# A change to a kernel

A Trainium2 kernel in Tile for eight cores. Each change is traced through the code before it is run; then its result is given, and at the end why.

## The reference

~~~python
import numpy as np
import jax
import jax.numpy as jnp
def _softmax(x, axis=-1):
    return jax.nn.softmax(x, axis=axis)
def _gelu(x):
    return jax.nn.gelu(x, approximate=True)
def _silu(x):
    return jax.nn.silu(x)
def _sigmoid(x):
    return jax.nn.sigmoid(x)
def _layernorm(x, axis=-1, eps=1e-05):
    m = jnp.mean(x, axis=axis, keepdims=True)
    v = jnp.var(x, axis=axis, keepdims=True)
    return (x - m) / jnp.sqrt(v + eps)
def _scatter_add(tgt, idx, src, axis=0):
    return tgt.at[idx].add(src)
def _segment_sum(src, seg, n):
    return jax.ops.segment_sum(src, seg, n)
kernel_name = 'mk_flamingo_gated_d1_seqx_r4_7d5304'
def setup_float32(seed: int=0):
    np.random.seed(seed)
    _w = jnp.asarray
    def _rec_inputs():
        import jax
        import jax.numpy as jnp
        _rk = jax.random.key(0)
        x = -0.0002928 + 1 * jax.random.normal(jax.random.fold_in(_rk, 1), (16, 128, 256), jnp.float32)
        _lenS = 128 - jax.random.randint(jax.random.fold_in(_rk, 7), (16,), 0, max(1, 128 // 4) + 1, jnp.int32)
        _lenS2 = 128 - jax.random.randint(jax.random.fold_in(_rk, 8), (16,), 0, max(1, 128 // 4) + 1, jnp.int32)
        _ctx_1024P = jax.random.normal(jax.random.fold_in(_rk, 11), (16, 16, 256), jnp.float32)
        _ctx_1024c = jax.random.dirichlet(jax.random.fold_in(_rk, 511), 0.3 * jnp.ones((16,), jnp.float32), (16, 128))
        _ctx_1024t = jnp.einsum('bsk,bkd->bsd', _ctx_1024c, _ctx_1024P)
        _ctx_1024t = _ctx_1024t * jax.lax.rsqrt(jnp.mean(jnp.square(_ctx_1024t)) + 1e-12) * 0.953939
        ctx_1024 = -1.39393e-06 + 0.999914 * (_ctx_1024t + 0.3 * jax.random.normal(jax.random.fold_in(_rk, 611), (16, 128, 256), jnp.float32))
        _g = jax.random.normal(jax.random.fold_in(_rk, 9001), (2, 1), jnp.float32)
        _g = jnp.sign(_g) * jnp.maximum(jnp.abs(_g), 1.0) + (_g == 0) * 1.0
        g_xattn = _g[0]
        g_ffn = _g[1]
        return (x, ctx_1024, g_xattn, g_ffn)
    x, ctx_1024, g_xattn, g_ffn = _rec_inputs()
    def _L0_xattn_setup():
        import jax, jax.numpy as jnp
        import numpy as np
        NUM_HEADS = 16
        key = jax.random.key(0)
        ks = jax.random.split(key, 8)
        B, S, E = (2, 512, 256)
        std = 0.02
        return {'q': jax.random.normal(ks[0], (B, S, E), dtype=jnp.float32), 'k': jax.random.normal(ks[1], (B, S, E), dtype=jnp.float32), 'v': jax.random.normal(ks[2], (B, S, E), dtype=jnp.float32), 'Wq': jax.random.normal(ks[3], (E, E), dtype=jnp.float32) * std, 'Wk': jax.random.normal(ks[4], (E, E), dtype=jnp.float32) * std, 'Wv': jax.random.normal(ks[5], (E, E), dtype=jnp.float32) * std, 'Wo': jax.random.normal(ks[6], (E, E), dtype=jnp.float32) * std, 'bo': jnp.zeros((E,), dtype=jnp.float32)}
    _L0_xattn_all = _L0_xattn_setup()
    _L0_xattn_in = {k: v for k, v in _L0_xattn_all.items() if k in ('Wq', 'Wk', 'Wv', 'Wo', 'bo')}
    del _L0_xattn_all
    def _L0_ffn_setup():
        import jax, jax.numpy as jnp
        import numpy as np
        DM = 256
        NEXPERTS = 32
        EXPERTSETS = 4
        EXPERTSIZE = 32
        BATCH, SEQ = (4, 512)
        key = jax.random.key(0)
        k0, k1, k2, k3 = jax.random.split(key, 4)
        scale = 0.02
        x = jax.random.normal(k0, (BATCH, SEQ, DM), jnp.float32)
        controller = jax.random.normal(k1, (DM, NEXPERTS, EXPERTSETS), jnp.float32) * scale
        f1 = jax.random.normal(k2, (DM, NEXPERTS, EXPERTSETS, EXPERTSIZE), jnp.float32) * scale
        bias = jnp.zeros((NEXPERTS, EXPERTSETS, EXPERTSIZE), jnp.float32)
        f2 = jax.random.normal(k3, (NEXPERTS, EXPERTSETS, EXPERTSIZE, DM), jnp.float32) * scale
        return {'x': x, 'controller': controller, 'f1': f1, 'bias': bias, 'f2': f2}
    _L0_ffn_all = _L0_ffn_setup()
    _L0_ffn_in = {k: v for k, v in _L0_ffn_all.items() if k in ('controller', 'f1', 'bias', 'f2')}
    del _L0_ffn_all
    return {'x': x, 'ctx_1024': ctx_1024, 'g_xattn': g_xattn, 'g_ffn': g_ffn, 'L0_xattn_Wq': _L0_xattn_in['Wq'], 'L0_xattn_Wk': _L0_xattn_in['Wk'], 'L0_xattn_Wv': _L0_xattn_in['Wv'], 'L0_xattn_Wo': _L0_xattn_in['Wo'], 'L0_xattn_bo': _L0_xattn_in['bo'], 'L0_ffn_controller': _L0_ffn_in['controller'], 'L0_ffn_f1': _L0_ffn_in['f1'], 'L0_ffn_bias': _L0_ffn_in['bias'], 'L0_ffn_f2': _L0_ffn_in['f2']}
def reference_float32(x, ctx_1024, g_xattn, g_ffn, L0_xattn_Wq, L0_xattn_Wk, L0_xattn_Wv, L0_xattn_Wo, L0_xattn_bo, L0_ffn_controller, L0_ffn_f1, L0_ffn_bias, L0_ffn_f2):
    import jax
    import jax.numpy as jnp
    def _L0_xattn_ref(q, k, v, Wq, Wk, Wv, Wo, bo):
        import jax, jax.numpy as jnp
        import numpy as np
        NUM_HEADS = 16
        B, S, E = q.shape
        H = NUM_HEADS
        D = E // H
        Q = (q @ Wq.T).reshape(B, S, H, D).transpose(0, 2, 1, 3)
        K = (k @ Wk.T).reshape(B, S, H, D).transpose(0, 2, 1, 3)
        V = (v @ Wv.T).reshape(B, S, H, D).transpose(0, 2, 1, 3)
        scores = jnp.einsum('bhsd,bhtd->bhst', Q, K)
        causal = jnp.tril(jnp.ones((S, S), dtype=bool))
        scores = jnp.where(causal, scores, -jnp.inf)
        scores = scores / np.sqrt(D).astype(np.float32)
        attn = jax.nn.softmax(scores, axis=-1)
        out = jnp.einsum('bhst,bhtd->bhsd', attn, V)
        out = out.transpose(0, 2, 1, 3).reshape(B, S, E)
        return out @ Wo.T + bo
    def _L0_ffn_ref(x, controller, f1, bias, f2):
        import jax, jax.numpy as jnp
        import numpy as np
        DM = 256
        NEXPERTS = 32
        EXPERTSETS = 4
        EXPERTSIZE = 32
        BATCH, SEQ = (4, 512)
        B, L, d = x.shape
        t = controller.shape[1]
        g = L // t
        grouped = x.reshape(B, g, t, d)
        logits = jnp.einsum('bgtd,des->bgtes', grouped, controller)
        tie = jnp.linspace(0.0, 1e-06, t, dtype=logits.dtype).reshape(t, 1, 1)
        logits = logits + tie
        perm = (logits == jnp.max(logits, axis=-3, keepdims=True)).astype(x.dtype)
        perm = jax.lax.stop_gradient(perm)
        dispatched = jnp.einsum('bgtd,bgtes->bgesd', grouped, perm)
        inner = jax.nn.relu(jnp.einsum('bgesd,desf->bgesf', dispatched, f1) + bias)
        intermediate = jnp.einsum('bgesf,esfd->bgesd', inner, f2)
        out = jnp.einsum('bgesd,bgtes->bgtd', intermediate, perm)
        return out.reshape(B, L, d)
    x = x + jnp.tanh(g_xattn[0]) * _L0_xattn_ref(_layernorm(x, axis=-1), ctx_1024, ctx_1024, L0_xattn_Wq, L0_xattn_Wk, L0_xattn_Wv, L0_xattn_Wo, L0_xattn_bo)
    x = x + jnp.tanh(g_ffn[0]) * _L0_ffn_ref(_layernorm(x, axis=-1), L0_ffn_controller, L0_ffn_f1, L0_ffn_bias, L0_ffn_f2)
    return x
_drawn_inputs = setup_float32
def setup_float32(seed=0):
    import zlib
    import numpy as np
    out = dict(_drawn_inputs(seed))
    spreads = {'L0_xattn_bo': (0.0, 0.1), 'L0_ffn_bias': (0.0, 0.553)}
    factors = {'L0_xattn_Wq': 8.0, 'L0_xattn_Wk': 8.0}
    for name, (base, spread) in spreads.items():
        noise = np.random.default_rng([zlib.crc32(name.encode()), seed]).standard_normal(out[name].shape)
        drawn = base * np.exp(spread * noise) if base else spread * noise
        out[name] = jnp.asarray(drawn.astype(out[name].dtype))
    for name, factor in factors.items():
        out[name] = (out[name] * factor).astype(out[name].dtype)
    return out
def setup_inputs():
    return {k: jnp.asarray(v).astype(jnp.bfloat16) for k, v in setup_float32(0).items()}
def reference(**inputs):
    out = reference_float32(**{k: v.astype(jnp.float32) for k, v in inputs.items()})
    return jax.tree.map(lambda v: v.astype(jnp.bfloat16), out)
~~~

## The kernel

This version passes the check below.

~~~python
from contextlib import ExitStack
import ml_dtypes
import numpy as np
from concourse import bass, mybir
from concourse.libnrt import get_dma_mask_from_physical, logical_to_physical_core_id
BF = mybir.dt.bfloat16
F32 = mybir.dt.float32
ALU = mybir.AluOpType
ACTF = mybir.ActivationFunctionType
AX = mybir.AxisListType
NEG = -1e30
def input_shard_spec():
    a = ("core_a", "core_b", "hbm")
    return {"x": (a, None, None), "ctx_1024": (a, None, None)}
def _consts():
    p = np.arange(128)
    q = np.arange(128)
    c2 = {}
    es_of = (p // 32) * 8 + (p % 32) % 8
    rep = np.zeros((128, 4, 128))
    for s in range(4):
        rep[s * 32 + es_of, s, p] = 1.0
    c2["rep"] = rep.reshape(128, 512)
    c2["gx"] = (((p % 32) // 8)[:, None] == (q // 32)[None, :]).astype(np.float32)
    t3 = np.zeros((128, 32), np.float32)
    rest = np.linspace(0.0, 1e-6, 32, dtype=np.float32)
    for k in range(3):
        part = rest.astype(ml_dtypes.bfloat16).astype(np.float32)
        t3[k] = part
        rest = rest - part
    c2["tie"] = t3
    return c2
def _pack(c):
    offs, o = {}, 0
    for k in c:
        offs[k] = (o, o + c[k].shape[1])
        o += c[k].shape[1]
    return np.concatenate(list(c.values()), axis=1).astype(np.float32).astype(ml_dtypes.bfloat16), offs, o
def kernel(tc, ins, outs):
    nc = tc.nc
    out = outs[0]
    c2 = _consts()
    a2, o2, n2 = _pack(c2)
    d2 = nc.inline_tensor(a2, name="cst2")
    with ExitStack() as es:
        sb = es.enter_context(tc.sbuf_pool(name="sb", bufs=1))
        wk = es.enter_context(tc.sbuf_pool(name="wk", bufs=2))
        ps = es.enter_context(tc.psum_pool(name="ps", bufs=2))
        es.enter_context(tc.manual_schedule())
        def pt(tag, shape, dt=F32):
            return ps.tile(shape, dt, name=f"p{tag}", tag=tag, bufs=2)
        x_sb = sb.tile([128, 2, 256], BF, name="x_sb")
        ctx_sb = sb.tile([128, 2, 256], BF, name="ctx_sb")
        wn = {k: sb.tile([128, 2, 256], BF, name=f"{k}_n") for k in ("Wq", "Wk")}
        wT = {k: sb.tile([128, 2, 256], BF, name=f"{k}_T") for k in ("Wv", "Wo")}
        cs2 = sb.tile([128, n2], BF, name="cs2")
        ctl = sb.tile([128, 2, 128], BF, name="ctl")
        bnp = sb.tile([128, 128], BF, name="bnp")
        g2 = sb.tile([128, 2], BF, name="g2")
        bop = sb.tile([128, 256], BF, name="bop")
        f1 = sb.tile([128, 2, 4096], BF, name="f1_sb")
        f2 = sb.tile([128, 32, 256], BF, name="f2_sb")
        dma = nc.sync.dma_start
        warm = sb.tile([128, 512], BF, name="warm")
        nc.vector.memset(warm[:], 0.0)
        nc.vector.memset(bnp[:], 0.0)
        nc.vector.memset(bop[:], 0.0)
        def wload(k):
            dma(out=wn[k][:], in_=ins[f"L0_xattn_{k}"][:, :].rearrange("(a p) d -> p a d", p=128))
        nc.scalar.preload_act_table_set("natural_log_exp_and_others")
        dma(out=x_sb[:, 0, :], in_=ins["x"][0, :, :])
        wload("Wk")
        dma(out=x_sb[:, 1, :], in_=ins["x"][1, :, :])
        dma(out=ctx_sb[:], in_=ins["ctx_1024"][:, :, :].rearrange("b t d -> t b d"))
        wload("Wq")
        for k in ("Wv", "Wo"):
            nc.sync.dma_start_transpose(out=wT[k][:], in_=ins[f"L0_xattn_{k}"][:, :])
        dma(out=g2[:, 0:1], in_=ins["g_xattn"][:].unsqueeze(0).to_broadcast([128, 1]))
        dma(out=g2[:, 1:2], in_=ins["g_ffn"][:].unsqueeze(0).to_broadcast([128, 1]))
        dma(out=bnp[0:32, :], in_=ins["L0_ffn_bias"][:, :, :].rearrange("e s f -> (e s f)").rearrange("(b p) -> b p", p=128))
        dma(out=bop[0:1, :], in_=ins["L0_xattn_bo"][:].unsqueeze(0))
        dma(out=cs2[:], in_=d2[:, :])
        dma(out=ctl[:], in_=ins["L0_ffn_controller"][:, :, :].rearrange("(a p) e s -> p a (e s)", p=128))
        f1r = ins["L0_ffn_f1"][:, :, :, :].rearrange("(a p) e s f -> p a (e s f)", p=128)
        f2r = ins["L0_ffn_f2"][:, :, :, :].rearrange("e s f d -> (e s f) d").rearrange("(b p) d -> p b d", p=128)
        for h in range(2):
            dma(out=f1[:, :, 2048 * h : 2048 * h + 2048], in_=f1r[:, :, 2048 * h : 2048 * h + 2048])
        for h in range(4):
            dma(out=f2[:, 8 * h : 8 * h + 8, :], in_=f2r[:, 8 * h : 8 * h + 8, :])
        def C(k):
            a, b = o2[k]
            return cs2[:, a:b]
        W4 = {}
        for k in ("Wk", "Wq"):
            W4[k] = sb.tile([128, 2, 16, 32], BF, name=f"{k}_4")
            nc.vector.memset(W4[k][:, :, :, 16:32], 0.0)
        epst = sb.tile([128, 1], F32, name="epst")
        nc.gpsimd.memset(epst[:], 1e-5)
        ones = sb.tile([128, 128], BF, name="ones")
        nc.gpsimd.memset(ones[:], 1.0)
        ident_t = sb.tile([128, 128], BF, name="ident")
        nc.gpsimd.affine_select(
            out=ident_t[:], in_=ones[:], pattern=[[-1, 128]], compare_op=ALU.is_equal, fill=0.0, base=0, channel_multiplier=1
        )
        ident = ident_t[:]
        mqk = sb.tile([128, 128], BF, name="mqk")
        nc.gpsimd.affine_select(
            out=mqk[:], in_=warm[:, 0:128], pattern=[[-1, 128]], compare_op=ALU.is_ge, fill=NEG, base=0, channel_multiplier=1
        )
        mkq = sb.tile([128, 128], BF, name="mkq")
        nc.gpsimd.affine_select(
            out=mkq[:], in_=warm[:, 0:128], pattern=[[1, 128]], compare_op=ALU.is_ge, fill=NEG, base=0, channel_multiplier=-1
        )
        nmx, ibd, pmX = [], [], []
        for n in ("nmx0", "nmx1"):
            t = sb.tile([128, 4, 128], BF, name=n)
            nc.gpsimd.memset(t[:], 0.0)
            nmx.append(t)
        vaug = sb.tile([128, 2, 16, 17], BF, name="vaug")
        nc.gpsimd.memset(vaug[:, :, :, 16:17], 1.0)
        every = [sb.tile([128, 8, 256], BF, name=f"every{b}") for b in range(2)]
        onesrow = sb.tile([128, 1], F32, name="onesrow")
        nc.vector.tensor_reduce(out=onesrow[:], in_=ident_t[:, 16::32], axis=AX.X, op=ALU.max)
        def ln_stats(src):
            st = wk.tile([128, 6], F32, name="st")
            nc.vector.bn_stats(out=st[:], in_=src)
            mv = wk.tile([128, 2], F32, name="mv")
            nc.vector.bn_aggr(out=mv[:], in_=st[:])
            return mv
        def ln_rstd(mv):
            ve = wk.tile([128, 1], F32, name="ve")
            nc.scalar.activation(out=ve[:], in_=mv[:, 1:2], func=ACTF.Ln, bias=epst[:])
            rs = wk.tile([128, 1], F32, name="rs")
            nc.scalar.activation(out=rs[:], in_=ve[:], func=ACTF.Exp, scale=-0.5)
            return mv, rs
        def ln_norm(src, dst, mv, rs):
            nc.vector.tensor_scalar(
                out=dst, in0=src, scalar1=mv[:, 0:1], scalar2=rs[:], op0=ALU.subtract, op1=ALU.mult
            )
        T = {}
        causal = {"S": mqk, "ST": mkq}
        def fill(tag, n, cols=512):
            w = pt(tag, [128, 512])
            for _ in range(n):
                nc.tensor.matmul(out=w[:, 0:cols], lhsT=warm[:, 0:128], rhs=warm[:, 0:cols], start=True, stop=True, skip_group_check=True)
        def masks(key, b, slots, tag):
            for i in slots:
                T[key, b, i] = pt(tag, [128, 4, 128])
                nc.tensor.matmul(
                    out=T[key, b, i][:],
                    lhsT=ident,
                    rhs=causal[key][:].unsqueeze(1).to_broadcast([128, 4, 128]),
                    start=True,
                    stop=False,
                    skip_group_check=True,
                )
        xln = sb.tile([128, 2, 256], BF, name="xln")
        kT = [sb.tile([128, 4, 128], BF, name=f"kT{b}") for b in range(2)]
        qT = [sb.tile([128, 4, 128], BF, name=f"qT{b}") for b in range(2)]
        xT = [sb.tile([128, 2, 128], BF, name=f"xT{b}") for b in range(2)]
        ctxT = [sb.tile([128, 2, 128], BF, name=f"ctxT{b}") for b in range(2)]
        copy = {"act": nc.scalar.copy, "dve": nc.vector.tensor_copy}
        def wtrans(k, tag):
            for ch in range(2):
                tp = pt(tag, [128, 256], BF)
                for et in range(2):
                    nc.tensor.transpose(
                        out=tp[:, et * 128 : et * 128 + 128], in_=wn[k][:, et, ch * 128 : ch * 128 + 128], identity=ident
                    )
                copy["dve" if ch else "act"](out=W4[k][:, ch, :, 0:16], in_=tp[:].rearrange("p (g r) -> p g r", r=16))
        def trans(dst, src, tag, eng):
            tp = pt(tag, [128, 2, 128], BF)
            for ch in range(2):
                nc.tensor.transpose(out=tp[:, ch, :], in_=src[:, ch * 128 : ch * 128 + 128], identity=ident)
            copy[eng](out=dst[:], in_=tp[:])
        def proj(k, src, vs, tag):
            p = pt(tag, [128, len(vs), 128])
            for n, v in enumerate(vs):
                for ch in range(2):
                    nc.tensor.matmul(
                        out=p[:, n, :],
                        lhsT=W4[k][:, ch, 4 * v : 4 * v + 4, :].rearrange("p g r -> p (g r)"),
                        rhs=src[:, ch, :],
                        start=ch == 0,
                        stop=ch == 1,
                        skip_group_check=True,
                    )
            return p
        def kproj(b, vs, tag, eng):
            p = proj("Wk", ctxT[b], vs, tag)
            o = kT[b][:, vs[0] : vs[-1] + 1, :]
            if eng == "act":
                nc.scalar.activation(out=o, in_=p[:], func=ACTF.Identity, bias=onesrow[:])
            else:
                nc.vector.tensor_scalar(out=o, in0=p[:], scalar1=onesrow[:], scalar2=None, op0=ALU.add)
        def qproj(b, vs, tag, eng):
            p = proj("Wq", xT[b], vs, tag)
            copy[eng](out=qT[b][:, vs[0] : vs[-1] + 1, :], in_=p[:])
        def vproj(b):
            p = pt("m", [128, 256])
            for ch in range(2):
                nc.tensor.matmul(out=p[:], lhsT=ctxT[b][:, ch, :], rhs=wT["Wv"][:, ch, :], start=ch == 0, stop=ch == 1)
            nc.scalar.copy(out=vaug[:, b, :, 0:16], in_=p[:].rearrange("p (h d) -> p h d", h=16))
        def scores(b, slots, vs=(0, 1, 2, 3)):
            for v in vs:
                for i in slots:
                    r = slice(32 * i, 32 * i + 17)
                    nc.tensor.matmul(
                        out=T["S", b, i][:, v, :], lhsT=qT[b][r, v, :], rhs=kT[b][r, v, :], start=False, stop=True, skip_group_check=True
                    )
        def rowmax(b, i):
            nc.vector.tensor_reduce(out=nmx[b][:, :, 32 * i + 16], in_=T["S", b, i][:], axis=AX.X, op=ALU.max, negate=True)
        qT2 = [sb.tile([128, 4, 128], BF, name=f"qTm{b}") for b in range(2)]
        def addmax0(b):
            T["am", b] = pt("m", [128, 4, 128])
            nc.tensor.matmul(out=T["am", b][:], lhsT=ident, rhs=qT[b][:], start=True, stop=False, skip_group_check=True)
        def addmax(b, eng):
            p = T["am", b]
            for v in range(4):
                nc.tensor.matmul(out=p[:, v, :], lhsT=nmx[b][:, v, :], rhs=ident, start=False, stop=True, skip_group_check=True)
            copy[eng](out=qT2[b][:], in_=p[:])
        def scoresT(b, slots, bare=None):
            for i in slots:
                if ("ST", b, i) not in T:
                    T["ST", b, i] = pt(bare, [128, 4, 128])
                    T["bare", b, i] = True
            for v in range(4):
                for i in slots:
                    r = slice(32 * i, 32 * i + 17)
                    nc.tensor.matmul(
                        out=T["ST", b, i][:, v, :], lhsT=kT[b][r, v, :], rhs=qT2[b][r, v, :], start=("bare", b, i) in T, stop=True, skip_group_check=True
                    )
        def expo(b, i):
            pT = wk.tile([128, 4, 128], BF, name="pT", bufs=8)
            nc.scalar.activation(out=pT[:], in_=T["ST", b, i][:], func=ACTF.Exp, scale=0.25)
            if ("bare", b, i) in T:
                pm = wk.tile([128, 4, 128], BF, name="pm", bufs=4)
                nc.gpsimd.affine_select(
                    out=pm[:], in_=pT[:], pattern=[[0, 4], [1, 128]], compare_op=ALU.is_ge, fill=0.0, base=0, channel_multiplier=-1
                )
                pT = pm
            T["p", b, i] = pT
        def pv(b, slots):
            if ("po", b) not in T:
                T["po", b] = pt("m", [128, 16, 17])
            for i in slots:
                for v in range(4):
                    h = 4 * v + i
                    nc.tensor.matmul(
                        out=T["po", b][:, h, :], lhsT=T["p", b, i][:, v, :], rhs=vaug[:, b, h, :], start=True, stop=True, skip_group_check=True
                    )
        def o_norm(b):
            po = T["po", b]
            rec = wk.tile([128, 16], F32, name="rec")
            nc.vector.reciprocal(out=rec[:], in_=po[:, :, 16])
            on = wk.tile([128, 16, 16], BF, name="on")
            nc.vector.tensor_tensor(
                out=on[:], in0=po[:, :, 0:16], in1=rec[:].unsqueeze(2).to_broadcast([128, 16, 16]), op=ALU.mult
            )
            T["on", b] = on[:].rearrange("p h d -> p (h d)")
        def o_trans(b, eng):
            tp = pt("C", [128, 2, 128], BF)
            for ch in range(2):
                nc.tensor.transpose(out=tp[:, ch, :], in_=T["on", b][:, ch * 128 : ch * 128 + 128], identity=ident)
            oT = wk.tile([128, 2, 128], BF, name="oT")
            copy[eng](out=oT[:], in_=tp[:])
            T["oT", b] = oT
        def o_bias(b):
            p = pt("C", [128, 256])
            nc.tensor.matmul(out=p[:], lhsT=ones[:], rhs=bop[:], start=True, stop=False, skip_group_check=True)
            T["wo", b] = p
        def o_proj(b):
            for ch in range(2):
                nc.tensor.matmul(
                    out=T["wo", b][:], lhsT=T["oT", b][:, ch, :], rhs=wT["Wo"][:, ch, :], start=False, stop=ch == 1, skip_group_check=True
                )
        def f_x1(b):
            x1 = wk.tile([128, 256], F32, name="x1")
            nc.vector.scalar_tensor_tensor(
                out=x1[:], in0=T["wo", b][:], scalar=tg[:, 0:1], in1=x_sb[:, b, :], op0=ALU.mult, op1=ALU.add
            )
            T["x1", b] = x1
        ob = sb.tile([128, 2, 256], BF, name="ob")
        dT = sb.tile([128, 2, 2, 2, 4, 64], BF, name="dT")
        def f_stats(b):
            T["mv", b] = ln_stats(T["x1", b][:])
        def f_rstd(b):
            T["mv", b] = ln_rstd(T["mv", b])
        def f_norm(b):
            xl = wk.tile([128, 256], BF, name="xl")
            ln_norm(T["x1", b][:], xl[:], *T["mv", b])
            T["xl", b] = xl
        def f_xlT(b):
            tp = pt("A", [128, 2, 128], BF)
            for ch in range(2):
                nc.tensor.transpose(out=tp[:, ch, :], in_=T["xl", b][:, ch * 128 : ch * 128 + 128], identity=ident)
            xlT = wk.tile([128, 2, 128], BF, name="xlT")
            nc.scalar.copy(out=xlT[:], in_=tp[:])
            T["xlT", b] = xlT
        def f_tie(b):
            pl = pt("m", [128, 4, 32])
            nc.tensor.matmul(
                out=pl[:], lhsT=ones[:], rhs=C("tie").unsqueeze(1).to_broadcast([128, 4, 32]), start=True, stop=False, skip_group_check=True
            )
            T["pl", b] = pl
        def f_logits(b):
            for ch in range(2):
                nc.tensor.matmul(
                    out=T["pl", b][:], lhsT=ctl[:, ch, :], rhs=T["xlT", b][:, ch, :], start=False, stop=ch == 1, skip_group_check=True
                )
        def f_mx(b):
            T["mx", b] = wk.tile([128, 4], F32, name="mx")
            nc.vector.tensor_reduce(out=T["mx", b][:], in_=T["pl", b][:], axis=AX.X, op=ALU.max)
        def f_eq(b):
            pl, mx = T["pl", b], T["mx", b]
            pm = pmX[b][:].rearrange("p g t -> p (g t)")
            diag = bass.AP(tensor=pm.tensor, offset=pm.offset, ap=[list(pm.ap[0]), [160, 4], [1, 32]])
            nc.vector.tensor_tensor(out=diag, in0=pl[:], in1=mx[:].unsqueeze(2).to_broadcast([128, 4, 32]), op=ALU.is_equal)
            T["diag", b] = diag
        def f_perm(b):
            pbd = wk.tile([128, 4, 128], BF, name="pbd")
            tp = pt("A", [128, 4, 128], BF)
            for g in range(4):
                nc.tensor.transpose(out=tp[:, g, :], in_=pmX[b][:, g, :], identity=ident)
            nc.vector.tensor_copy(out=pbd[:], in_=tp[:])
            T["pbd", b] = pbd
        def f_dispatch(b, hf):
            for ch in range(2):
                T["pd", hf, ch] = pt("AB"[ch], [128, 4, 64])
                nc.tensor.matmul(
                    out=T["pd", hf, ch][:],
                    lhsT=T["xl", b][:, ch * 128 : ch * 128 + 128],
                    rhs=T["pbd", b][:, :, hf * 64 : hf * 64 + 64],
                    start=True,
                    stop=True,
                    skip_group_check=True,
                )
        def f_dT(b, hf):
            for ch in range(2):
                copy["act" if ch == 0 else "dve"](out=dT[:, hf, ch, b, :, :], in_=T["pd", hf, ch][:])
        def f_rep(b):
            px = pt("m", [128, 4, 128])
            rep = C("rep").rearrange("p (s r) -> p s r", s=4)
            for s in range(4):
                nc.tensor.matmul(out=px[:, s, :], lhsT=rep[:, s, :], rhs=T["diag", b], start=True, stop=True, skip_group_check=True)
            T["px", b] = px
        def f_pX(b):
            pc = wk.tile([128, 4, 128], BF, name="pc")
            nc.scalar.copy(out=pc[:], in_=T["px", b][:])
            pX = wk.tile([128, 4, 128], BF, name="pX")
            nc.gpsimd.tensor_tensor(out=pX[:], in0=pc[:], in1=C("gx").unsqueeze(1).to_broadcast([128, 4, 128]), op=ALU.mult)
            T["pX", b] = pX
        def f_bias():
            for hf in range(2):
                T["pi", hf] = pt("C", [128, 2, 16, 16])
                nc.tensor.matmul(
                    out=T["pi", hf][:],
                    lhsT=bnp[:],
                    rhs=BMc[:, 16 * hf : 16 * hf + 16, :].unsqueeze(1).to_broadcast([128, 2, 16, 16]),
                    start=True,
                    stop=False,
                    skip_group_check=True,
                )
        def f_inner(b, hf, kks):
            for kk in kks:
                k = 16 * hf + kk
                for ch in range(2):
                    nc.tensor.matmul(
                        out=T["pi", hf][:, b, kk, :].rearrange("p (g e) -> p g e", g=4),
                        lhsT=f1[:, ch, k * 128 : k * 128 + 128],
                        rhs=dT[:, hf, ch, b, :, kk * 4 : kk * 4 + 4],
                        start=False,
                        stop=ch == 1,
                        skip_group_check=True,
                    )
        def f_relu(b, hf):
            t = ibd[b][:, 8 * hf : 8 * hf + 8, :, :]
            piv = T["pi", hf][:, b, :, :].rearrange("p (a two) (g e) -> p a two g e", two=2, g=4)
            for par in range(2):
                o = t[:, :, par, :].rearrange("p a (g e) -> p a g e", g=4)[:, :, :, 4 * par : 4 * par + 4]
                nc.scalar.activation(out=o, in_=piv[:, :, par, :, :], func=ACTF.Relu)
        def f_second(b, sets):
            t = ibd[b]
            if ("it", b) not in T:
                T["it", b] = wk.tile([128, 4, 256], BF, name="it")
            it = T["it", b]
            for s in sets:
                p2 = pt("AB"[s % 2], [128, 256])
                for par in range(2):
                    for j in range(4):
                        a = s * 4 + j
                        nc.tensor.matmul(
                            out=p2[32 * j : 32 * j + 32, :],
                            lhsT=t[:, a, par, :],
                            rhs=f2[:, 2 * a + par, :],
                            start=par == 0,
                            stop=par == 1,
                            skip_group_check=True,
                            tile_position=(0, 32 * j),
                        )
                copy["dve" if s % 2 == 0 else "act"](out=it[:, s, :], in_=p2[:])
        def f_comb(b, sets, first=False, last=False):
            if first:
                T["pf", b] = pt("m", [128, 256])
            for s in sets:
                nc.tensor.matmul(
                    out=T["pf", b][:],
                    lhsT=T["pX", b][:, s, :],
                    rhs=T["it", b][:, s, :],
                    start=first and s == sets[0],
                    stop=last and s == sets[-1],
                    skip_group_check=True,
                )
        def f_out(b):
            nc.vector.scalar_tensor_tensor(
                out=ob[:, b, :], in0=T["pf", b][:], scalar=tg[:, 1:2], in1=T["x1", b][:], op0=ALU.mult, op1=ALU.add
            )
        outv = out[:, :, :].rearrange("(r b) t d -> b t r d", b=2)
        def send(b, n):
            for arm in tc.SwitchCoreId([mybir.EngineType.Pool, mybir.EngineType.SP], n=512):
                rank = arm.logical % 8
                parity = arm.node_id_4 & 1
                first = arm.logical - rank
                phys = [logical_to_physical_core_id(first + r, parity, trn_type="TRN2") for r in range(8)]
                assert phys[rank] == int(arm) % 128 and {p // 8 for p in phys} == {phys[0] // 8}
                masks_to_0 = [get_dma_mask_from_physical(p, phys[0]) for p in phys]
                if rank == 0:
                    nc.sync.dma_start(out=outv[b][:, 0, :], in_=ob[:, b, :])
                    if b == 0:
                        cc.wait_entry_barrier(synchronizes=[every[0][:], every[1][:]])
                    cc.wait_inc(cc.sems[b], sum(bin(m).count("1") for m in masks_to_0[1:]), acquire=[every[b][:]])
                    cuts = [1 + 7 * k // n for k in range(n + 1)]
                    for r in (slice(*c) for c in zip(cuts, cuts[1:])):
                        nc.sync.dma_start(out=outv[b][:, r, :], in_=every[b][:, r, :])
                else:
                    cc.remote_dma(
                        every[b][:, rank, :],
                        ob[:, b, :],
                        remote_sem=cc.sems[b],
                        pid=phys[0] % 8,
                        routing_id=arm.pa.rid,
                        dma_engine_mask=masks_to_0[rank],
                    )
        al, lo, hi = (0, 1, 2, 3), (0, 1), (2, 3)
        fill("m", 1)
        masks("S", 0, lo, "A")
        masks("S", 0, hi, "B")
        mv0 = ln_rstd(ln_stats(x_sb[:, 0, :]))
        mv1 = ln_stats(x_sb[:, 1, :])
        ln_norm(x_sb[:, 0, :], xln[:, 0, :], *mv0)
        for b in range(2):
            t = sb.tile([128, 4, 128], BF, name=f"pmX{b}")
            nc.gpsimd.memset(t[:], 0.0)
            pmX.append(t)
        for b in range(2):
            t = sb.tile([128, 16, 2, 32], BF, name=f"ibd{b}")
            nc.gpsimd.memset(t[:], 0.0)
            ibd.append(t)
        BMc = sb.tile([128, 32, 16], BF, name="BMc")
        ones4 = ones[:].unsqueeze(2).to_broadcast([128, 128, 16])
        nc.gpsimd.affine_select(
            out=BMc[:], in_=ones4[:, 0:32, :], pattern=[[1, 32], [0, 16]], compare_op=ALU.is_equal, fill=0.0, base=0, channel_multiplier=-1
        )
        zero4 = warm[:].rearrange("p (k g e) -> p k g e", k=32, g=4)
        nc.gpsimd.affine_select(
            out=BMc[32:36, :, :].rearrange("p k (g e) -> p k g e", g=4),
            in_=zero4[32:36],
            pattern=[[0, 32], [0, 4], [1, 4]],
            compare_op=ALU.is_equal,
            fill=NEG,
            base=0,
            channel_multiplier=-1,
        )
        nc.gpsimd.affine_select(
            out=bnp[32:36, :].rearrange("p (e f) -> p e f", e=4),
            in_=ones[32:36, :].rearrange("p (e f) -> p e f", e=4),
            pattern=[[1, 4], [0, 32]],
            compare_op=ALU.is_equal,
            fill=0.0,
            base=0,
            channel_multiplier=-1,
        )
        wtrans("Wk", "C")
        mv1 = ln_rstd(mv1)
        trans(ctxT[0], ctx_sb[:, 0, :], "m", "dve")
        trans(xT[0], xln[:, 0, :], "m", "dve")
        wtrans("Wq", "C")
        ln_norm(x_sb[:, 1, :], xln[:, 1, :], *mv1)
        kproj(0, lo, "m", "act")
        kproj(0, hi, "m", "dve")
        qproj(0, lo, "C", "act")
        qproj(0, hi, "C", "dve")
        trans(ctxT[1], ctx_sb[:, 1, :], "m", "act")
        trans(xT[1], xln[:, 1, :], "m", "act")
        scores(0, al, lo)
        scores(0, al, hi)
        for i in range(4):
            rowmax(0, i)
        kproj(1, al, "m", "act")
        qproj(1, al, "m", "act")
        masks("S", 1, lo, "C")
        masks("S", 1, hi, "A")
        tg = sb.tile([128, 2], F32, name="tg")
        eg = sb.tile([128, 2], F32, name="eg")
        nc.scalar.activation(out=eg[:], in_=g2[:], func=ACTF.Exp, scale=2.0)
        rg = sb.tile([128, 2], F32, name="rg")
        e1 = sb.tile([128, 2], F32, name="e1")
        nc.gpsimd.tensor_scalar(out=e1[:], in0=eg[:], scalar1=1.0, scalar2=None, op0=ALU.add)
        vproj(0)
        scores(1, al)
        addmax0(0)
        addmax(0, "act")
        vproj(1)
        for i in range(4):
            rowmax(1, i)
        masks("ST", 0, (2,), "C")
        scoresT(0, lo, "B")
        masks("ST", 0, (3,), "C")
        scoresT(0, hi)
        addmax0(1)
        for i in range(4):
            expo(0, i)
        addmax(1, "dve")
        masks("ST", 1, hi, "A")
        nc.vector.reciprocal(out=rg[:], in_=e1[:])
        nc.gpsimd.tensor_scalar(out=tg[:], in0=rg[:], scalar1=-2.0, scalar2=1.0, op0=ALU.mult, op1=ALU.add)
        fill("B", 1, 256)
        pv(0, lo)
        pv(0, hi)
        o_norm(0)
        scoresT(1, lo, "B")
        scoresT(1, hi)
        for i in range(4):
            expo(1, i)
        o_bias(0)
        fill("C", 2, 256)
        o_trans(0, "dve")
        fill("m", 2, 256)
        o_proj(0)
        f_x1(0)
        cc = es.enter_context(tc.collective(replica_groups=[list(range(8))], shared_outs=[e[:] for e in every], sems=2))
        fill("C", 2, 256)
        pv(1, hi)
        pv(1, lo)
        f_tie(0)
        f_stats(0)
        f_rstd(0)
        o_norm(1)
        f_norm(0)
        o_bias(1)
        fill("B", 4, 256)
        o_trans(1, "act")
        f_xlT(0)
        o_proj(1)
        f_logits(0)
        f_x1(1)
        f_mx(0)
        f_eq(0)
        f_tie(1)
        fill("B", 2, 256)
        f_bias()
        f_stats(1)
        f_perm(0)
        f_rstd(1)
        f_rep(0)
        f_norm(1)
        f_dispatch(0, 0)
        f_dispatch(0, 1)
        f_dT(0, 0)
        f_dT(0, 1)
        f_xlT(1)
        f_inner(0, 0, range(16))
        f_pX(0)
        f_relu(0, 0)
        f_logits(1)
        f_mx(1)
        f_eq(1)
        f_inner(0, 1, range(16))
        f_relu(0, 1)
        f_perm(1)
        f_second(0, lo)
        f_second(0, hi)
        f_dispatch(1, 0)
        f_dT(1, 0)
        f_dispatch(1, 1)
        f_dT(1, 1)
        f_rep(1)
        f_comb(0, al, first=True, last=True)
        f_out(0)
        send(0, 4)
        f_pX(1)
        f_inner(1, 0, range(16))
        f_relu(1, 0)
        f_inner(1, 1, range(16))
        f_relu(1, 1)
        f_second(1, al)
        f_comb(1, al, first=True, last=True)
        f_out(1)
        send(1, 1)
~~~

## The check

Each version is built for the chip and then run in the instruction-level simulator with its race detector on. The run must end, and the outputs must be finite and agree with the reference within bounds. A version can fail by a data race, a semaphore race, a deadlock, NaN or inf, wrong values, a read of memory that it has not written, or a refusal by the build. The simulator fills memory that was never written with NaN and refuses most reads of bytes that still belong to an earlier tile. Tile gives a tile its slot at its first write; tiles of one tag take their slots in the order in which the code first writes them, while other ready work may be reordered; a deadlock over slots is found when the kernel is built.

## Change 1, to the kernel above

~~~diff
--- before.py
+++ after.py
@@ -47,8 +47,11 @@
         wk = es.enter_context(tc.sbuf_pool(name="wk", bufs=2))
         ps = es.enter_context(tc.psum_pool(name="ps", bufs=2))
         es.enter_context(tc.manual_schedule())
+        banks = {k: [f"{k}0", f"{k}1"] for k in "ABCm"}
         def pt(tag, shape, dt=F32):
-            return ps.tile(shape, dt, name=f"p{tag}", tag=tag, bufs=2)
+            t = banks[tag].pop(0)
+            banks[tag].append(t)
+            return ps.tile(shape, dt, name=f"p{t}", tag=t, bufs=1)
         x_sb = sb.tile([128, 2, 256], BF, name="x_sb")
         ctx_sb = sb.tile([128, 2, 256], BF, name="ctx_sb")
         wn = {k: sb.tile([128, 2, 256], BF, name=f"{k}_n") for k in ("Wq", "Wk")}
@@ -83,10 +86,10 @@
         dma(out=ctl[:], in_=ins["L0_ffn_controller"][:, :, :].rearrange("(a p) e s -> p a (e s)", p=128))
         f1r = ins["L0_ffn_f1"][:, :, :, :].rearrange("(a p) e s f -> p a (e s f)", p=128)
         f2r = ins["L0_ffn_f2"][:, :, :, :].rearrange("e s f d -> (e s f) d").rearrange("(b p) d -> p b d", p=128)
-        for h in range(2):
-            dma(out=f1[:, :, 2048 * h : 2048 * h + 2048], in_=f1r[:, :, 2048 * h : 2048 * h + 2048])
         for h in range(4):
-            dma(out=f2[:, 8 * h : 8 * h + 8, :], in_=f2r[:, 8 * h : 8 * h + 8, :])
+            dma(out=f1[:, :, 1024 * h : 1024 * h + 1024], in_=f1r[:, :, 1024 * h : 1024 * h + 1024])
+        for a, z in ((0, 8), (8, 14), (14, 20), (20, 26), (26, 32)):
+            dma(out=f2[:, a:z, :], in_=f2r[:, a:z, :])
         def C(k):
             a, b = o2[k]
             return cs2[:, a:b]
@@ -160,6 +163,11 @@
         xT = [sb.tile([128, 2, 128], BF, name=f"xT{b}") for b in range(2)]
         ctxT = [sb.tile([128, 2, 128], BF, name=f"ctxT{b}") for b in range(2)]
         copy = {"act": nc.scalar.copy, "dve": nc.vector.tensor_copy}
+        def scaled(eng, o, i, g):
+            if eng == "act":
+                nc.scalar.activation(out=o, in_=i, func=ACTF.Identity, scale=g)
+            else:
+                nc.vector.tensor_scalar(out=o, in0=i, scalar1=g, scalar2=None, op0=ALU.mult)
         def wtrans(k, tag):
             for ch in range(2):
                 tp = pt(tag, [128, 256], BF)
@@ -263,32 +271,30 @@
             for ch in range(2):
                 nc.tensor.transpose(out=tp[:, ch, :], in_=T["on", b][:, ch * 128 : ch * 128 + 128], identity=ident)
             oT = wk.tile([128, 2, 128], BF, name="oT")
-            copy[eng](out=oT[:], in_=tp[:])
+            scaled(eng, oT[:], tp[:], tg[:, 0:1])
             T["oT", b] = oT
-        def o_bias(b):
-            p = pt("C", [128, 256])
-            nc.tensor.matmul(out=p[:], lhsT=ones[:], rhs=bop[:], start=True, stop=False, skip_group_check=True)
-            T["wo", b] = p
+        def o_bias():
+            X = ps.tile([128, 2, 256], F32, name="pX", tag=banks["m"].pop(0), bufs=1)
+            nc.tensor.matmul(out=X[:], lhsT=ident, rhs=x_sb[:], start=True, stop=False, skip_group_check=True)
+            nc.tensor.matmul(
+                out=X[:], lhsT=ones[:], rhs=bop2[:].unsqueeze(1).to_broadcast([128, 2, 256]), start=False, stop=False, skip_group_check=True
+            )
+            for b in range(2):
+                T["x1", b] = X[:, b, :]
         def o_proj(b):
             for ch in range(2):
                 nc.tensor.matmul(
-                    out=T["wo", b][:], lhsT=T["oT", b][:, ch, :], rhs=wT["Wo"][:, ch, :], start=False, stop=ch == 1, skip_group_check=True
+                    out=T["x1", b], lhsT=T["oT", b][:, ch, :], rhs=wT["Wo"][:, ch, :], start=False, stop=ch == 1, skip_group_check=True
                 )
-        def f_x1(b):
-            x1 = wk.tile([128, 256], F32, name="x1")
-            nc.vector.scalar_tensor_tensor(
-                out=x1[:], in0=T["wo", b][:], scalar=tg[:, 0:1], in1=x_sb[:, b, :], op0=ALU.mult, op1=ALU.add
-            )
-            T["x1", b] = x1
         ob = sb.tile([128, 2, 256], BF, name="ob")
         dT = sb.tile([128, 2, 2, 2, 4, 64], BF, name="dT")
         def f_stats(b):
-            T["mv", b] = ln_stats(T["x1", b][:])
+            T["mv", b] = ln_stats(T["x1", b])
         def f_rstd(b):
             T["mv", b] = ln_rstd(T["mv", b])
         def f_norm(b):
             xl = wk.tile([128, 256], BF, name="xl")
-            ln_norm(T["x1", b][:], xl[:], *T["mv", b])
+            ln_norm(T["x1", b], xl[:], *T["mv", b])
             T["xl", b] = xl
         def f_xlT(b):
             tp = pt("A", [128, 2, 128], BF)
@@ -326,9 +332,10 @@
             T["pbd", b] = pbd
         def f_dispatch(b, hf):
             for ch in range(2):
-                T["pd", hf, ch] = pt("AB"[ch], [128, 4, 64])
+                if hf == 0:
+                    T["pd", ch] = pt("AB"[ch], [128, 2, 4, 64])
                 nc.tensor.matmul(
-                    out=T["pd", hf, ch][:],
+                    out=T["pd", ch][:, hf, :, :],
                     lhsT=T["xl", b][:, ch * 128 : ch * 128 + 128],
                     rhs=T["pbd", b][:, :, hf * 64 : hf * 64 + 64],
                     start=True,
@@ -337,9 +344,9 @@
                 )
         def f_dT(b, hf):
             for ch in range(2):
-                copy["act" if ch == 0 else "dve"](out=dT[:, hf, ch, b, :, :], in_=T["pd", hf, ch][:])
+                copy["act" if ch == 0 else "dve"](out=dT[:, hf, ch, b, :, :], in_=T["pd", ch][:, hf, :, :])
         def f_rep(b):
-            px = pt("m", [128, 4, 128])
+            px = pt("B", [128, 4, 128])
             rep = C("rep").rearrange("p (s r) -> p s r", s=4)
             for s in range(4):
                 nc.tensor.matmul(out=px[:, s, :], lhsT=rep[:, s, :], rhs=T["diag", b], start=True, stop=True, skip_group_check=True)
@@ -348,7 +355,7 @@
             pc = wk.tile([128, 4, 128], BF, name="pc")
             nc.scalar.copy(out=pc[:], in_=T["px", b][:])
             pX = wk.tile([128, 4, 128], BF, name="pX")
-            nc.gpsimd.tensor_tensor(out=pX[:], in0=pc[:], in1=C("gx").unsqueeze(1).to_broadcast([128, 4, 128]), op=ALU.mult)
+            nc.gpsimd.tensor_tensor(out=pX[:], in0=pc[:], in1=gxt[:].unsqueeze(1).to_broadcast([128, 4, 128]), op=ALU.mult)
             T["pX", b] = pX
         def f_bias():
             for hf in range(2):
@@ -399,22 +406,19 @@
                             tile_position=(0, 32 * j),
                         )
                 copy["dve" if s % 2 == 0 else "act"](out=it[:, s, :], in_=p2[:])
-        def f_comb(b, sets, first=False, last=False):
-            if first:
-                T["pf", b] = pt("m", [128, 256])
+        def f_comb(b, sets, last=False):
             for s in sets:
                 nc.tensor.matmul(
-                    out=T["pf", b][:],
+                    out=T["x1", b],
                     lhsT=T["pX", b][:, s, :],
                     rhs=T["it", b][:, s, :],
-                    start=first and s == sets[0],
+                    start=False,
                     stop=last and s == sets[-1],
                     skip_group_check=True,
                 )
         def f_out(b):
-            nc.vector.scalar_tensor_tensor(
-                out=ob[:, b, :], in0=T["pf", b][:], scalar=tg[:, 1:2], in1=T["x1", b][:], op0=ALU.mult, op1=ALU.add
-            )
+            nc.vector.tensor_copy(out=ob[:, b, 0:128], in_=T["x1", b][:, 0:128])
+            nc.scalar.copy(out=ob[:, b, 128:256], in_=T["x1", b][:, 128:256])
         outv = out[:, :, :].rearrange("(r b) t d -> b t r d", b=2)
         def send(b, n):
             for arm in tc.SwitchCoreId([mybir.EngineType.Pool, mybir.EngineType.SP], n=512):
@@ -505,7 +509,15 @@
         nc.scalar.activation(out=eg[:], in_=g2[:], func=ACTF.Exp, scale=2.0)
         rg = sb.tile([128, 2], F32, name="rg")
         e1 = sb.tile([128, 2], F32, name="e1")
-        nc.gpsimd.tensor_scalar(out=e1[:], in0=eg[:], scalar1=1.0, scalar2=None, op0=ALU.add)
+        one1 = sb.tile([128, 1], F32, name="one1")
+        nc.gpsimd.memset(one1[:], 1.0)
+        nc.scalar.activation(out=e1[:], in_=eg[:], func=ACTF.Ln, bias=one1[:])
+        nc.scalar.activation(out=rg[:], in_=e1[:], func=ACTF.Exp, scale=-1.0)
+        nc.gpsimd.tensor_scalar(out=tg[:], in0=rg[:], scalar1=-2.0, scalar2=1.0, op0=ALU.mult, op1=ALU.add)
+        gxt = sb.tile([128, 128], BF, name="gxt")
+        nc.gpsimd.tensor_scalar(out=gxt[:], in0=C("gx"), scalar1=tg[:, 1:2], scalar2=None, op0=ALU.mult)
+        bop2 = sb.tile([128, 256], BF, name="bop2")
+        nc.gpsimd.tensor_scalar(out=bop2[:], in0=bop[:], scalar1=tg[:, 0:1], scalar2=None, op0=ALU.mult)
         vproj(0)
         scores(1, al)
         addmax0(0)
@@ -522,8 +534,6 @@
             expo(0, i)
         addmax(1, "dve")
         masks("ST", 1, hi, "A")
-        nc.vector.reciprocal(out=rg[:], in_=e1[:])
-        nc.gpsimd.tensor_scalar(out=tg[:], in0=rg[:], scalar1=-2.0, scalar2=1.0, op0=ALU.mult, op1=ALU.add)
         fill("B", 1, 256)
         pv(0, lo)
         pv(0, hi)
@@ -532,32 +542,27 @@
         scoresT(1, hi)
         for i in range(4):
             expo(1, i)
-        o_bias(0)
+        o_bias()
+        o_trans(0, "dve")
         fill("C", 2, 256)
-        o_trans(0, "dve")
-        fill("m", 2, 256)
         o_proj(0)
-        f_x1(0)
         cc = es.enter_context(tc.collective(replica_groups=[list(range(8))], shared_outs=[e[:] for e in every], sems=2))
         fill("C", 2, 256)
         pv(1, hi)
         pv(1, lo)
-        f_tie(0)
         f_stats(0)
         f_rstd(0)
         o_norm(1)
         f_norm(0)
-        o_bias(1)
-        fill("B", 4, 256)
+        fill("B", 7, 256)
+        f_tie(0)
         o_trans(1, "act")
         f_xlT(0)
         o_proj(1)
         f_logits(0)
-        f_x1(1)
         f_mx(0)
         f_eq(0)
-        f_tie(1)
-        fill("B", 2, 256)
+        fill("B", 1, 256)
         f_bias()
         f_stats(1)
         f_perm(0)
@@ -569,6 +574,7 @@
         f_dT(0, 0)
         f_dT(0, 1)
         f_xlT(1)
+        f_tie(1)
         f_inner(0, 0, range(16))
         f_pX(0)
         f_relu(0, 0)
@@ -585,7 +591,7 @@
         f_dispatch(1, 1)
         f_dT(1, 1)
         f_rep(1)
-        f_comb(0, al, first=True, last=True)
+        f_comb(0, al, last=True)
         f_out(0)
         send(0, 4)
         f_pX(1)
@@ -594,6 +600,6 @@
         f_inner(1, 1, range(16))
         f_relu(1, 1)
         f_second(1, al)
-        f_comb(1, al, first=True, last=True)
+        f_comb(1, al, last=True)
         f_out(1)
         send(1, 1)
~~~

### Trace

1. Hunks in order.
- `pt` now draws single-buffer tags A0, A1, B0, B1, C0, C1, m0, m1 by rotation. Eight tags make eight banks.
- The f1 load becomes four DMAs and the f2 load five.
- `scaled` is new. `o_trans` multiplies by `tg[:, 0:1]`.
- `o_bias` takes one m tag for good as tile X `[128, 2, 256]` F32. `o_proj`, `f_stats`, `f_norm`, `f_comb` and `f_out` all use X, and the SBUF x1 goes.
- `f_dispatch` packs both halves into one bank per ch. `f_rep` moves from m to B.
- `pX` is multiplied by `gxt`. `f_out` becomes two copies, on DVE and ACT.
- `tg` is computed earlier through Ln and Exp. `gxt` and `bop2` are new.
- The schedule moves `f_tie`, `o_bias` and the fills.

2. Do the weight loads still cover everything? For f1, h = 0..3 gives columns 0–1023 through 3072–4095, which is 4096. For f2 the cuts 0, 8, 14, 20, 26, 32 leave no gap. Both are covered.

3. Which m bank does X take? The `pt("m")` calls in order are: fill m0, ctxT0 m1, xT0 m0, kproj lo m1, kproj hi m0, ctxT1 m1, xT1 m0, kproj(1) m1, qproj(1) m0, vproj(0) m1, addmax0(0) m0, vproj(1) m1, addmax0(1) m0, po(0) m1. `banks["m"].pop(0)` then yields m0, whose last tile was am(1), read by `addmax(1, "dve")` earlier in the code. The tag is not appended again, so X keeps m0 and the list is [m1].

Could the lone m1 block? po(1) follows po(0), whose reads are in `o_norm(0)`, issued earlier. `f_tie(0)` follows `o_norm(1)`. `f_tie(1)` follows `f_eq(0)`, the last read of pl(0). No later `pt("m")` exists, since `f_rep` and `f_comb` left that tag. Every wait points backward.

4. Could strict rotation deadlock on C? Wk takes C0, C1; Wq C0, C1; qproj(0) C0, C1; S(1,0) C0; S(1,1) C1. ST(0,2) takes C0 after `rowmax(1, 0)`, and ST(0,3) takes C1 after `rowmax(1, 1)`. Then come o_trans(0) C0 (after expo(0,2)), the fill C1, the second fill C0, o_trans(1) C1, and `f_bias` C0 and C1. The pi tiles live to the last relu, and nobody asks for C afterwards.

5. Tag A: S(0,0) A0, S(0,1) A1; S(1,2) A0, S(1,3) A1; ST(1,2) A0, ST(1,3) A1; xlT(0) A0; perm(0) A1; pd A0; xlT(1) A1; perm(1) A0; second(0) s0 A1, s2 A0; pd(1) A1; second(1) s0 A0, s2 A1. Each predecessor's last reader stands before the successor's first write. For instance, perm(1) on A0 follows `f_dT(0, 1)`.

6. Tag B: S(0,2) B0, S(0,3) B1; ST(0,0) B0, ST(0,1) B1; fill B0; ST(1,0) B1, ST(1,1) B0; fill 7 B1; fill 1 B0; rep(0) B1; pd B0; second(0) s1 B1, s3 B0; pd(1) B1; rep(1) B0; second(1) s1 B1, s3 B0. Is px still held when B1 is wanted? `f_pX(0)` copies it before `f_second(0, lo)`, and `f_pX(1)` copies px(1) before `f_second(1, al)`. No cycle forms.

7. Does X accumulate rightly? The first matmul has `start=True`, identity times `x_sb`, 512 F32 columns: exactly one 2 KiB bank. It clears and then sets the bits over all 512 columns and all four quadrants. The second adds `ones` times `bop2`. Rows of `bop` other than row 0 are zero from the memset, so every output row gets tg·bo. `o_proj` and `f_comb` use `start=False` and add. DVE reads do not alter the bits; the Trainium skill's PSUM page says only TensorE changes them. No other tile enters m0, so no foreign `first_mm` clears them. `stop` has no effect on hardware by the same page.

8. Is the sum the old one? Before, x1 = tg0·(o·Wo + bo) + x. Now oT is scaled by tg0, a value equal on all partitions because `g2` is broadcast, and bo is scaled in `bop2`. The second gate is in `gxt`, so `pX` carries tg1 into `f_comb`. `f_out` then only copies x1 + tg1·ffn. `f_stats(b)` and `f_norm(b)` stand before `f_comb(b)`, so the layernorm reads X without the ffn term; Tile's tracking keeps the write behind those reads. Rounding `gxt` and `bop2` to bf16 costs about 2^-9 relative. The routing comparison already rests on bf16 `xl`, so a near-tie flip is conceivable but not newly likely.

9. Gate: eg = e^{2g}, e1 = Ln(eg + 1), rg = e^{-e1} = 1/(1 + e^{2g}), tg = 1 − 2rg = tanh(g). `one1` is memset before use. Ln and Exp are in the preloaded set. |g| of a few units gives finite values. `tg`, `gxt` and `bop2` are all written before `o_bias`, `o_trans` and `f_pX` are called, and `cs2` and `bop` have their DMAs far earlier.

10. Operand legality. ACT Identity with a pointer scale on PSUM bf16: the ScalarE page allows per-partition scale operands, and the PSUM page any-dtype PSUM reads. `tensor_scalar` on DVE has one PSUM tensor plus a pointer scalar, which is legal. `bn_stats` and `ln_norm` read one PSUM input, and `tensor_copy` likewise. The three GpSimd `tensor_scalar` operations touch only SBUF, with F32 pointer scalars. The Trainium skill does not say anything against a pointer scalar there.

11. Packed dispatch: hf = 0 writes columns 0–255 and hf = 1 columns 256–511, each `start=True`. The second clears bits, not data, and nothing accumulates on the first half, so `f_dT` reads right values. For b = 1 the ACT and DVE reads of hf = 0 precede the PE write of hf = 1 in the same bank. Tile sees one tile on two engines and orders them by bank.

12. Bank conflict on X? `f_stats(0)` and `f_norm(0)` on DVE against `o_proj(1)` on PE touch disjoint columns of m0. In `f_out`, DVE reads columns 0–127 and ACT 128–255 of the same half, same bank and quadrants; the PSUM page warns that even two reads collide. Both go through the one tile X, and Tile serializes any same-bank pair of two engines within a tensor, reads included. The slices therefore cost time rather than safety. The waits always name earlier instructions.

13. Sending: `ob[:, b, :]` now has two writers, on disjoint columns. The DMA and `cc.remote_dma` in `send` read the whole slice, so Tile makes them depend on both. The semaphore counts in `send` are untouched. The removed x1 buffer has no remaining reader, since `f_x1` calls are gone and `T["x1", b]` is set in `o_bias()` before `o_proj(0)`.

14. Weighing: no slot cycle, lost accumulation, unwritten read or illegal operand was found. The riskiest new access is the pair of reads in `f_out` on one bank, closed by both going through `T["x1", b]`, one tile whose bank Tile serializes. What remains is rounding near routing ties. The forecast is that the version passes.

Verdict before the run: it passes the check (chance of passing: 85 in 100).

### Result

The version passed the check.

## Why change 1 passed

A near version gave wrong values:

~~~text
AssertionError: relative error 7.072198e-01 > 2e-2
assert 0.7072198332370854 < 0.02
~~~

From that version to this one (the hunks that bear on the fault; 5 others are left out):

~~~diff
--- before.py
+++ after.py
@@ -274,11 +274,12 @@
             scaled(eng, oT[:], tp[:], tg[:, 0:1])
             T["oT", b] = oT
-        def o_bias(b):
-            if b == 0:
-                t = banks["m"].pop(0)
-                T["X"] = ps.tile([128, 2, 256], F32, name="pX", tag=t, bufs=1)
-            T["x1", b] = T["X"][:, b, :]
-            nc.tensor.matmul(out=T["x1", b], lhsT=ident, rhs=x_sb[:, b, :], start=True, stop=False, skip_group_check=True)
-            nc.tensor.matmul(out=T["x1", b], lhsT=ones[:], rhs=bop2[:], start=False, stop=False, skip_group_check=True)
+        def o_bias():
+            X = ps.tile([128, 2, 256], F32, name="pX", tag=banks["m"].pop(0), bufs=1)
+            nc.tensor.matmul(out=X[:], lhsT=ident, rhs=x_sb[:], start=True, stop=False, skip_group_check=True)
+            nc.tensor.matmul(
+                out=X[:], lhsT=ones[:], rhs=bop2[:].unsqueeze(1).to_broadcast([128, 2, 256]), start=False, stop=False, skip_group_check=True
+            )
+            for b in range(2):
+                T["x1", b] = X[:, b, :]
         def o_proj(b):
             for ch in range(2):
@@ -540,6 +543,5 @@
         for i in range(4):
             expo(1, i)
-        o_bias(0)
-        o_bias(1)
+        o_bias()
         o_trans(0, "dve")
         fill("C", 2, 256)
~~~

The place where this could most easily break is the shared accumulator X: both batches' residual sums sit in one PSUM bank from `o_bias()` to `f_out(1)`. `o_bias()` opens it once, with `nc.tensor.matmul(out=X[:], lhsT=ident, rhs=x_sb[:], start=True, ...)` over all 512 F32 columns, and every later matmul into X has `start=False`.

The near version opened the bank twice: `o_bias(0)` and then `o_bias(1)` each issued a `start=True` matmul on 256 columns of the same tile. The Trainium skill's PSUM page gives the rule: a `first_mm` matmul clears the has_written bits of the whole 2 KiB bank in the quadrants it writes, not only of its own columns. So the second opening cleared the bits of batch 0's half after x and the bias had been summed there. The first `o_proj(0)` matmul then overwrote that half, and batch 0 lost its residual and bias. Values stay finite but wrong, which fits `relative error 7.072198e-01`: about 0.707, likely one of two equal halves losing its dominant x term.

The five hunks left out are not printed; the printed ones remove exactly the second opening.

On a chip. No chip run of this version is shown, and a pass in the simulator leaves that open.

The trace in hindsight. The forecast was right. Step 7 decided it: one `start=True` over the whole bank, and no other tile of tag m0 afterwards.

Step 3 is right: the printed order gives vproj(1) m1, addmax0(1) m0, po(0) m1, so am(1) is the last tile on m0 before X. Recounted, steps 2 to 6 hold. Step 10 is wrong in one detail that changes nothing: of the three GpSimd `tensor_scalar` operations, the one that writes `tg` takes the immediates -2.0 and 1.0, and only those that write `gxt` and `bop2` take pointer scalars.

The run settles the doubt in step 8: rounding `gxt` and `bop2` to bf16 flips no routing beyond the bound. The two readers of X in `f_out` (step 12) rest on Tile's same-bank ordering, and nothing shown says whether the simulator reports a bank collision.

To carry over. When two accumulations are open at once in one PSUM bank, check that only the first matmul in that bank and quadrant has `start=True`, since a second one clears the other's bits although its columns are disjoint.
